# A change to a kernel

A Trainium2 kernel in raw Bass. Each change is traced through the code before it is run; then its result is given, and at the end why.

## The inputs

From the reference program:

~~~python
kernel_name = 'mk_adaln_ffn_d2_seqx_r8_7c649d'
~~~

The reference program's inputs, by name, type and shape:

~~~text
x: float32 [64, 32, 512]
cond_512: float32 [64, 64]
L0_cond_weights: float32 [4, 32, 32, 3]
L0_cond_biases: float32 [4, 32]
L0_cond_mod_w: float32 [4, 32, 64]
L0_cond_mod_b: float32 [4, 32]
L0_ffn_gate_w: float32 [16, 512]
L0_ffn_bias: float32 [16]
L0_ffn_Wg: float32 [16, 256, 512]
L0_ffn_Wu: float32 [16, 256, 512]
L0_ffn_Wd: float32 [16, 512, 256]
L0_ffn_Sg: float32 [256, 512]
L0_ffn_Su: float32 [256, 512]
L0_ffn_Sd: float32 [512, 256]
L1_cond_weights: float32 [4, 32, 32, 3]
L1_cond_biases: float32 [4, 32]
L1_cond_mod_w: float32 [4, 32, 64]
L1_cond_mod_b: float32 [4, 32]
L1_ffn_W_base: float32 [512, 512]
L1_ffn_b_base: float32 [512]
L1_ffn_W_gate: float32 [8, 512]
L1_ffn_A: float32 [8, 16, 512]
L1_ffn_B: float32 [8, 512, 16]
~~~

## The kernel

This version passes the check below. Parts that the changes do not touch are left out, as marked.

~~~python
import numpy as np
from contextlib import ExitStack
import concourse.bass as bass
import concourse.mybir as mybir
P = 128
B, C, L = 64, 32, 512
SPG = P // C
NG = B * C // P
STYLE, LAYERS, TAPS = 64, 4, 3
NTAP = 17
HC = L // P
E0, TOP0, I0 = 16, 4, 256
IC = I0 // P
E1, R1, TOP1 = 8, 16, 2
GU = 2 * I0
NA = E1 + E1 * R1
PACK = HC * (L + NA) + L
DOWN = HC * GU
NPACK = 1 + E0 + 1
TILES = NG * TOP0 + E0
# ... lines 21 to 23 left out
CONV_SCALE = 1.0 / float(np.sqrt(C * TAPS ** 2))
# ... lines 25 to 32 stand in the diff
C_SP = C_P + 1
C_FIRST = C_SP + E0
C_TRI = (C_FIRST + E0 + 7) // 8 * 8
C_ONE = C_TRI + P
C_T = C_ONE + P
C_END = C_T + TILES
def build(nc, a, out):
    F, R, I, U = mybir.dt.float32, mybir.dt.float32r, mybir.dt.int32, mybir.dt.uint32
    ALU, ACT, AX = mybir.AluOpType, mybir.ActivationFunctionType, mybir.AxisListType
    ADD, SUB, MUL = ALU.add, ALU.subtract, ALU.mult
    ds = bass.ds
    ctx = ExitStack()
    with ctx:
        top = [nc.sbuf_base]
        def at(name, shape, dt, offset=None):
            size = int(np.prod(shape[1:])) * 4
            if offset is None:
                offset = (top[0] + 31) // 32 * 32
                top[0] = offset + size
            return nc.alloc_sbuf_tensor_at(name, shape, dt, offset=offset), offset
        def new(name, shape, dt=F):
            return at(name, shape, dt)[0]
        pack, pack_at = at("pack", [P, 4, 2, PACK], R)
        SLOT = 2 * PACK
# ... lines 57 to 68 stand in the diff
        bt.append(new("back_taps1", [P, 2, 12, P], R))
        k3 = new("k3", [P, 2, KM, C])
        edges = new("edges", [P, 2, 2, 3, NG])
        beta = new("beta", [P, 2, NG])
        xrow, xrow_at = at("xrow", [P, 2, L], F)
        crow, crow_at = at("crow", [P, 2, L], F)
        xT = new("xT", [P, 2, 2, HC, P], R)
        tin, tin_at = at("tin", [P, 2, L], F)
        sg, sg_at = at("sg", [P, 2, I0], F)
        z, z_at = at("z", [P, 2, I0], F)
        zT, zT_at = at("zT", [P, 2, 2, IC, P], R)
        ty = at("ty", [P, 2, L], F, crow_at)[0]
        con, con_at = at("con", [P, C_END], F)
        ident = con[:, C_ID:C_ID + P]
# ... lines 83 to 90 stand in the diff
        gateF = new("gateF", [P, HC, E0])
        gateT = new("gateT", [P, 2, HC, E0], R)
# ... lines 93 to 106 left out
        before = new("before", [P, E0])
# ... lines 108 to 113 stand in the diff
        wsum = new("wsum", [P, NG])
# ... lines 115 to 128 left out
        craw, cu, fw = [], [], []
# ... lines 130 to 141 left out
        def ends(name, G, n, first, second):
            make = lambda k, size, off: at(f"{name}_{k}", [P, size * G], F, off)[0]
            e = {"G": G, "x": [make(f"x{k}", 16, first + k * 64 * G) for k in range(n)],
                 "y": make("y", 16, first + n * 64 * G)}
            e["u"] = [make(f"u{h}", 12, second + h * 48 * G) for h in range(2)]
            e["v"] = [make(f"v{h}", 10, second + 96 * G + h * 40 * G) for h in range(2)]
            e["e"] = make("e", 10, second + 176 * G)
            e["o"] = make("o", 8, second + 216 * G)
            e["padded"] = e["x"] + [e["y"]] + e["u"] + e["v"]
# ... lines 151 to 163 stand in the diff
        csum = at("csum", [P, 2, L], F, csum_at)[0]
        assert csum_at + 2 * L * 4 <= rawp_at + 2 * PACK * 4
        def both_ends(rows, u, n):
            flat, q = rows[:, :, :].rearrange("p u l -> p (u l)"), L - n
            cut, first = ((flat[:, 0:2 * q], 0), (flat[:, 2 * n:2 * L], L - 2 * n))[u]
            return cut.rearrange("p (e q) -> p e q", q=q)[:, :, first:first + n]
# ... lines 170 to 182 stand in the diff
        ytok = nc.dram_tensor("token_y", (NG * P, L), F).ap()
        xs = nc.dram_tensor("sorted_x", (ROWS, L), F).ap()
        ys = nc.dram_tensor("tile_y", (TILES * P, L), F).ap()
        x1d = nc.dram_tensor("x1_rows", (NG * P, L), F).ap()
        fw1d = nc.dram_tensor("taps1", (P, NTAP * P), F).ap()
        LAST = 4
        RANK = P
        HT = 3 * P
        def place(package):
            return package % 4
        def hold(eng, semaphore, count):
            eng.wait_ge(semaphore, count)
            eng.nop(nofuse=True)
        def wait(eng, semaphore, count):
            eng.wait_ge(semaphore, count)
        def sem(name):
            return ctx.enter_context(nc.semaphore(name))
# ... lines 200 to 210 left out
        s_dsum = sem("demod_sums")
# ... lines 212 to 215 left out
        s_blank = sem("composite_zeroed")
# ... lines 217 to 226 left out
        s_a3h, s_a3 = sem("a3_high"), sem("a3_ready")
# ... lines 228 to 245 stand in the diff
        s_gate = [sem(f"gate_sums{c}") for c in range(2)]
# ... lines 247 to 250 left out
        s_saved = [sem(f"crow_saved{u}") for u in range(2)]
        s_hot = sem("one_hots")
        s_rank = sem("ranks")
# ... lines 254 to 263 left out
        s_raw = [sem(f"raw_pack_in{u}") for u in range(3)]
        s_pk_hi = sem("pack_high")
        s_pk = sem("pack_ready")
# ... lines 267 to 298 left out
        NB = NG // 2
# ... lines 300 to 304 left out
        def spread(v, n):
# ... lines 306 to 311 stand in the diff
            sp.dma_start(styl[:, :], a["style_t"]).then_inc(s_setup_in[0], 16)
# ... lines 313 to 320 stand in the diff
            sp.dma_start(craw[1][:, :, :], a["conv1"]).then_inc(s_setup_in[2], 16)
            sp.dma_start(modT[:, 1, :, :, :], a["mod_t"][:, 1, :, :, :]).then_inc(s_mod_in, 16)
            sp.dma_start(gateF[:, :, :], a["gate_t"]).then_inc(s_gate_in, 16)
# ... lines 324 to 343 stand in the diff
                sp.dma_start(tin[:, u, :], src[ds(row, P), :]).then_inc(s_tx[u], 16)
            for u in range(2):
                sp.wait_ge(s_saved[u], 16 * NB)
# ... lines 347 to 362 left out
            sp.wait_ge(s_pk, 2 * NPACK)
# ... lines 364 to 370 left out
            def keep_x1(g):
                sp.wait_ge(s_comb, g + 1)
                sp.dma_start(x1d[g * P:(g + 1) * P, :], csum[:, g % 2, :]).then_inc(s_x1s[g % 2], 16)
            def load_x1(g):
# ... lines 375 to 381 stand in the diff
                sp.dma_start(res[:, g % 2, :], x1d[g * P:(g + 1) * P, :]).then_inc(s_res[g % 2], 16)
# ... lines 383 to 391 left out
            sp.wait_ge(s_tdn, NG + TILES)
            sp.dma_start(fw[2][:, :, :].rearrange("p k n -> p (k n)"), fw1d).then_inc(s_fw_in, 16)
            for u in range(2):
                sp.sem_inc(s_out[u], 16)
            for g in range(EARLY_SUMS):
# ... lines 397 to 406 stand in the diff
                    if 0 <= 2 * i - 2 + u < NG:
                        residual(2 * i - 2 + u)
# ... lines 409 to 420 stand in the diff
# ... lines 421 to 424 left out
            for w in range(2):
                ins = act.activation(A3[:, 0, w, :], k3[:, c, :, :].rearrange("p m n -> p (m n)"), ACT.Copy,
                                     scale=scale_of(c, 2, 2 * (n % NB) + w))
# ... lines 428 to 436 left out
        def a1_high(act, n):
            c = n // NB
# ... lines 439 to 474 stand in the diff
            act.wait_ge(s_edges, 1 if c == 0 else 2 + g // PART)
# ... lines 476 to 483 stand in the diff
            act.wait_ge(s_xt[c], g + 1)
            act.activation(xT[:, u, 0, :, :].rearrange("p c t -> p (c t)"), bank[6 + u][:, :], ACT.Copy)\
               .then_inc(s_xth[c], 1)
        def lower(dve, dst, src, scale, high):
            return dve.scalar_tensor_tensor(out=dst, in0=src, scalar=scale, in1=high.bitcast(F), op0=MUL, op1=SUB)
# ... lines 489 to 495 left out
        def a2_low(dve, n):
            c = n // NB
            dve.wait_ge(s_a2h, n + 1)
            for w in range(2):
                flat = lambda p, w=w: A2[:, p, w, :, :].rearrange("p m n -> p (m n)")
                ins = lower(dve, flat(1), bank[2][:, w * 256:w * 256 + 256], scale_of(c, 1, 2 * (n % NB) + w), flat(0))
# ... lines 502 to 529 stand in the diff
            flat = lambda p: xT[:, u, p, :, :].rearrange("p c t -> p (c t)")
            dve.tensor_tensor(flat(1), bank[6 + u][:, :], flat(0).bitcast(F), SUB).then_inc(s_xtl[c], 1)
        def products(pe, dst, terms, start=True, stop=True):
            n = len(terms) * len(PARTS)
            k = 0
            for lhs, rhs in terms:
                for p, q in PARTS:
                    mm = pe.matmul(dst, lhs(p), rhs(q), start=start and k == 0, stop=stop and k == n - 1)
                    k += 1
            return mm
# ... lines 540 to 552 left out
        def back2(pe, n):
# ... lines 554 to 559 left out
            products_into(pe, [(both[:, :, (2 - k) * C:(2 - k + KM) * C], lambda p, k=k: bt[c][:, p, 9 + k, :],
                                lambda q: A3[:, q, :, :]) for k in range(TAPS)]).then_inc(s_p2, 1)
# ... lines 562 to 591 stand in the diff
        def turn_taps(pe, c, first):
            pe.wait_ge(s_fw[c], 1)
            for k in range(3):
                for j in range(4):
                    mm = pe.transpose(bank[first + k][:, j * P:(j + 1) * P], fw[c][:, 4 * k + j, :], ident)
                mm.then_inc(s_turned[c], 1)
        def back_taps_high(act, c, first):
            for k in range(3):
                act.wait_ge(s_turned[c], k + 1)
                act.activation(bt[c][:, 0, 4 * k:4 * k + 4, :].rearrange("p k n -> p (k n)"), bank[first + k][:, :],
                               ACT.Copy).then_inc(s_bth[c], 1)
        def back_taps_low(dve, c, first):
            for k in range(3):
                dve.wait_ge(s_bth[c], k + 1)
                flat = lambda p: bt[c][:, p, 4 * k:4 * k + 4, :].rearrange("p k n -> p (k n)")
                dve.tensor_tensor(flat(1), bank[first + k][:, :], flat(0).bitcast(F), SUB).then_inc(s_bt[c], 1)
# ... lines 608 to 633 left out
        def ends_evict(dve, link, j, stage):
            c, e = min(j, 1), (ends0 if j == 0 else ends1)
            G = e["G"]
# ... lines 637 to 669 left out
        def bias_evict(dve, link, c, stage):
# ... lines 671 to 675 left out
            if stage < 2:
                dve.scalar_tensor_tensor(out=v, in0=bia[:, c, stage + 1, :], scalar=2.0, in1=v,
                                         op0=MUL, op1=ADD).then_inc(s_bias_step, 1)
            else:
                dve.tensor_scalar(beta[:, c, :], v, vec[:, c, 1, 3:4], None, ADD).then_inc(s_bias_step, 1)
# ... lines 681 to 683 left out
        def _(act):
            def squares(c):
                act.wait_ge(s_setup_in[1 + c], 16)
                for lay, src in ((0, 0), (1, 12), (2, 6), (3, 9)):
                    ins = act.activation(csq[c][:, 3 * lay:3 * lay + 3, :], craw[c][:, src:src + 3, :], ACT.Square,
                                         scale=CONV_SCALE)
                ins.then_inc(s_squared, 1)
            def roots(c):
                act.wait_ge(s_dvar, c + 1)
                act.activation(dtmp[:, c, :, :], dem[:, c, :, :], ACT.Sqrt).then_inc(s_root, 1)
            squares(0)
# ... lines 695 to 701 stand in the diff
                act.activation(tg[:, :, :], logit[:, :, :], ACT.Tanh, scale=0.5).then_inc(s_tanh, 1)
            a3_high(act, 0)
# ... lines 704 to 715 stand in the diff
                if n < NB:
# ... lines 717 to 736 stand in the diff
# ... lines 737 to 748 left out
            def rows(h, u):
                act.wait_ge(s_tdn, 2 * h + u + 1)
                act.wait_ge(s_tys[u], 16 * h + 16)
                act.activation(ty[:, u, :], bank[4 + u][:, :], ACT.Copy).then_inc(s_ty, 1)
# ... lines 753 to 788 left out
            def low_high(g):
                u = g % 2
                act.wait_ge(s_ht, g + 1)
                act.activation(hwT[:, u, 0, :], bank[2 + u][:, HT:HT + P], ACT.Copy).then_inc(s_hth, 1)
# ... lines 793 to 795 left out
            for k in range(-2, NB):
# ... lines 797 to 801 left out
                if 0 <= k + 1 < NB:
# ... lines 803 to 812 stand in the diff
                        xt_high_of(act, 1, 2 * i - 2 + u)
                if i < NB:
# ... lines 815 to 821 stand in the diff
                    conv_rows(act, 1, 2 * i + 1)
                if i + 1 < NB:
                    x_high(act, 1, 2 * i + 3)
# ... lines 825 to 832 stand in the diff
            sview = styl[:, :].rearrange("k (g b) -> k b g", b=SPG)
            def styles(c):
                if c:
                    pe.wait_ge(s_mod_in, 16)
                for layer in range(LAYERS):
                    for b in range(SPG):
                        mm = pe.matmul(bank[4 * c][:, layer * NG:(layer + 1) * NG], modT[:, c, layer, b, :],
                                       sview[:, b, :], start=b == 0, stop=b == SPG - 1)
                mm.then_inc(s_sty, 1)
            def demods(c):
# ... lines 843 to 846 left out
                mm.then_inc(s_dsum, 1)
# ... lines 848 to 858 left out
            def ranks(i, b, cols=(RANK, RANK + E0)):
                pe.wait_ge(s_hot, i + 1)
                for u in range(2):
                    dst = bank[b][:, cols[u]:cols[u] + E0]
                    pe.matmul(dst, con[:, C_TRI:C_TRI + P], picked[:, u, :], start=True, stop=False)
                    if u == 1:
                        pe.matmul(dst, con[:, C_ONE:C_ONE + P], picked[:, 0, :], start=False, stop=False)
                    mm = pe.matmul(dst, con[:, C_ONE:C_ONE + P], before[:, :], start=False, stop=True)
                mm.then_inc(s_rank, 1)
# ... lines 868 to 877 left out
            for u in range(2):
                back0(pe, u)
# ... lines 880 to 886 stand in the diff
                n = i + 1
                if n < NB:
                    if n == 1:
                        pe.wait_ge(s_bt[1], 3)
# ... lines 891 to 916 stand in the diff
# ... lines 917 to 925 left out
            def turn(h, u):
# ... lines 927 to 929 left out
                mm.then_inc(s_txt, 1)
# ... lines 931 to 1065 left out
        def forward_taps(eng, c, link):
# ... lines 1067 to 1102 left out
            eng.tensor_copy(k_(5), d_(0)).then_inc(s_k3[c], 1)
        @block.vector
        def _(dve):
            count = [0]
            def link(ins):
                count[0] += 1
                ins.then_inc(s_chain, 1)
# ... lines 1110 to 1117 stand in the diff
            for t_ in ends0["padded"]:
                dve.memset(t_[:, :], 0.0)
            dve.memset(before[:, :], 0.0)
# ... lines 1121 to 1126 stand in the diff
                link(tt(qv[:, :, 0, :], qv[:, :, 0, :], qv[:, :, 1, :], ADD))
                link(tt(qv[:, :, 0, :], qv[:, :, 0, :], qv[:, :, 2, :], ADD))
            def styles(c):
# ... lines 1130 to 1135 left out
                tt(dtmp[:, c, :, :], mod_s[:, c, :, :], mod_s[:, c, :, :], MUL).then_inc(s_sq, 1)
# ... lines 1137 to 1232 left out
            x_low(dve, 0, 1)
            tap_sums(1)
# ... lines 1235 to 1242 stand in the diff
            dve.wait_ge(s_gate_in, 48)
# ... lines 1244 to 1247 left out
            for i in range(NB):
# ... lines 1249 to 1254 left out
                if n + 1 < NB:
# ... lines 1256 to 1278 stand in the diff
            last_logits, last_choose, last_place = routing[NB - 1]
# ... lines 1280 to 1404 left out
            def late1(i):
# ... lines 1406 to 1449 left out
                def result(u):
                    dve.wait_ge(s_sum, 2 * i + u + 1)
                    dve.wait_ge(s_out[u], 16 * i + 16)
# ... lines 1453 to 1458 stand in the diff
# ... lines 1459 to 1462 left out
                if 0 <= k + 1 < NB:
# ... lines 1464 to 1470 stand in the diff
                    x_low(dve, 1, k - 4)
                if k > 4:
                    ends_evict(dve, link, 1, k - 5)
            for i in range(NB + 2):
                if i == 0:
                    ends_evict(dve, link, 1, 3)
                if 0 < i <= NB:
                    largest, likeliest, weigh, rank_low, _ = late1(i - 1)
                    for u in range(2):
# ... lines 1480 to 1485 stand in the diff
                if 0 < i <= NB:
# ... lines 1487 to 1494 left out
                for g in SUMS.get(i, ()):
# ... lines 1496 to 1501 stand in the diff
                if i + 1 < NB:
                    x_low(dve, 1, 2 * i + 3)
        @block.gpsimd
        def _(pool):
            count = [0]
            def link(ins):
# ... lines 1508 to 1551 stand in the diff
                    if i:
                        hold(pool, s_scat[u], 16 * TOP0 * i)
                    hold(pool, s_saved[u], 16 * i + 16)
                    pool.dma_start(prow[:, u, :], xtok[g * P:(g + 1) * P, :]).then_inc(s_pool_in[u], 16)
                hold(pool, s_slots, i + 2)
                for u in range(2):
                    g = 2 * i + u
                    hold(pool, s_pool_in[u], 16 * i + 16)
                    for k in range(TOP0):
                        pool.indirect_dma_start(out=xs,
# ... lines 1562 to 1567 stand in the diff
            scatters(NB - 1)
# ... lines 1569 to 1576 left out
            for m in range(4, NPACK):
                through = pool.value_load(tab[0:1, 2, m - 4:m - 3], min_val=NG, max_val=NG + TILES)
                hold(pool, s_tdn, through)
                split_pack(m)
# ... lines 1581 to 1587 stand in the diff
                hold(pool, s_cx[u], 16 * (g // 2 + 1))
                hold(pool, s_gsh[u], 16 * (g // 2 + 1))
# ... lines 1590 to 1596 left out
            pool.wait_ge(s_tdn, NG + TILES)
# ... lines 1598 to 1600 left out
            for u in range(2):
                pool.wait_ge(s_tys[u], 16 * ((NG + TILES) // 2 + 1))
# ... lines 1603 to 1683 left out
~~~

## The check

Each version is built for the chip and then run in the instruction-level simulator with its race detector on. The run must end, and the outputs must be finite and agree with the reference within bounds. A version can fail by a data race, a semaphore race, a deadlock, NaN or inf, wrong values, a read of memory that it has not written, or a refusal by the build. The simulator fills memory that was never written with NaN and refuses most reads of bytes that still belong to an earlier tile.

## Change 1, to the kernel above

~~~diff
--- before.py
+++ after.py
@@ -25,8 +25,12 @@
 EPS = 1e-8
 BLUR = 0.125
 KM, K2, K1, K0 = 6, 8, 7, 9
-REACH = 4
-XW = L + 2 * REACH
+REACH, PH = 2, L // 2
+XW = PH + 2 * REACH
+STEPS5 = 5
+INNER = PH - 3
+PART2 = 2 * C
+TAPROW = (K0 + 2) * PART2
 C_ID = 0
 C_E = P
 C_P = C_E + E0
@@ -57,12 +61,12 @@
         slot0, slot1, slot2, slot3 = [pack_at + k * SLOT * 4 for k in range(4)]
         top[0] = slot3
         bt = [new("back_taps0", [P, 2, 12, P], R)]
-        xin, xin_at = at("xin", [P, 2, 2, XW], R)
+        xin, xin_at = at("xin", [P, 2, 2, 2, XW], R)
         A2 = new("A2", [P, 2, 2, K2, C], R)
         A1 = new("A1", [P, 2, 2, K1 * C], R)
         top[0] = max(top[0], slot3 + SLOT * 4)
         rawp, rawp_at = at("rawp", [P, 2, PACK], F)
-        kernel0, kernel0_at = at("composite", [P, 2, 2, K0, P], R)
+        kernel0, kernel0_at = at("composite", [P, 2, 2, STEPS5, 2, 2 * PART2], R)
         raw1, _ = at("raw1", [P, PACK], F, kernel0_at)
         raws = [rawp[:, 0, :], raw1[:, :], rawp[:, 1, :]]
         A3 = new("A3", [P, 2, 2, KM * C], R)
@@ -83,8 +87,6 @@
         vec = new("vec", [P, 2, 2, LAYERS])
         styl = new("styl", [STYLE, B])
         mod_s = new("mod_s", [P, 2, LAYERS, NG])
-        dem = new("dem", [P, 2, LAYERS, NG])
-        dtmp = new("dtmp", [P, 2, LAYERS, NG])
         scl = new("scl", [P, 2, LAYERS, NG])
         bia = new("bia", [P, 2, LAYERS, NG])
         edge = new("edge", [P, 2, NG])
@@ -108,6 +110,8 @@
         rank = new("rank", [P, 2, E0])
         slotf = new("slotf", [P, 2, TOP0])
         prow, prow_at = at("prow", [P, 2, L], F)
+        dem = at("dem", [P, 2, LAYERS, NG], F, prow_at)[0]
+        dtmp = at("dtmp", [P, 2, LAYERS, NG], F, prow_at + 2 * LAYERS * NG * 4)[0]
         counts = new("counts", [P, E0])
         plan = new("plan", [P, 10, E0])
         plani = new("plani", [P, 2, E0], I)
@@ -151,13 +155,16 @@
             return e, first + (n + 1) * 64 * G, second + 248 * G
         ends0, e0_end, e0_all = ends("ends0", NG, 1, tin_at, tin_at + 2 * 64 * NG)
         csq.append(at("csq1", [P, 12, P], F, e0_all)[0])
+        kernels0 = at("kernels0", [P, 2, TAPROW], R, e0_all)[0]
+        assert 2 * TAPROW <= 12 * P
         assert e0_all + 12 * P * 4 <= zT_at + 2 * 2 * IC * P * 4
-        EARLY, PART = 10, 4
-        kernels1 = [at("kernels1a", [P, EARLY, 2, K0, C], R, slot0)[0],
-                    at("kernels1b", [P, NG - EARLY, 2, K0, C], R, slot2)[0]]
-        after0, after2 = slot0 + EARLY * 2 * K0 * C * 4, slot2 + (NG - EARLY) * 2 * K0 * C * 4
-        fw.append(at("fw1_again", [P, NTAP, P], F, after2)[0])
-        ends1, e1_end, e1_all = ends("ends1", PART, NG // PART, after0, after2 + NTAP * P * 4)
+        EARLY, PART = 8, 4
+        kernels1 = [at("kernels1a", [P, EARLY, TAPROW], R, slot0)[0],
+                    at("kernels1b", [P, NG - EARLY, TAPROW], R, slot2)[0]]
+        after0, after2 = slot0 + EARLY * TAPROW * 4, slot2 + (NG - EARLY) * TAPROW * 4
+        fw.append(at("fw1_again", [P, NTAP, P], F, slot3)[0])
+        assert slot3 + NTAP * P * 4 <= xin_at
+        ends1, e1_end, e1_all = ends("ends1", PART, NG // PART, after0, after2)
         assert e1_end <= slot1 and e1_all <= slot3
         gath = at("gath", [P, 2, TOP0 + 1, L], F, rawp_at)[0]
         csum_at = rawp_at + 2 * (TOP0 + 1) * L * 4
@@ -170,13 +177,15 @@
         low = at("low", [P, 2, NA], F, con_at + C_TRI * 4)[0]
         assert 2 * NA <= C_END - C_TRI
         res = at("res", [P, 2, L], F, tin_at)[0]
-        hw = at("hw", [P, 2, P], F, z_at)[0]
+        hw = at("hw", [P, 2, P], F, zT_at + 2 * 2 * P * 4)[0]
+        xrow_b = at("xrow_b", [P, 2, L], F, sg_at)[0]
+        assert sg_at + 2 * L * 4 <= zT_at
         hwT = at("hwT", [P, 2, 2, P], R, zT_at)[0]
         yo = at("yo", [P, 2, L], F, prow_at)[0]
         hot_all = at("hot_all", [P, NG, TOP0, E0], F, kernel0_at + PACK * 4)[0]
         zero = at("zero", [P, L], F, xrow_at + L * 4)[0]
         cmp_t = at("cmp_t", [1, TILES, E0], F, kernel0_at + PACK * 4)[0]
-        assert TILES * E0 <= 4 * K0 * P - PACK
+        assert TILES * E0 <= 4 * STEPS5 * 4 * PART2 - PACK
         assert top[0] <= nc.sbuf_usable_end, (top[0], nc.sbuf_usable_end)
         bank = [ctx.enter_context(nc.psum_tensor(f"bank{k}", [P, 512], F)) for k in range(8)]
         xtok = nc.dram_tensor("token_x", (NG * P, L), F).ap()
@@ -228,18 +237,20 @@
         s_p2, s_a2h, s_a2 = sem("a2_sums"), sem("a2_high"), sem("a2_ready")
         s_p1, s_a1h, s_a1 = sem("a1_sums"), sem("a1_high"), sem("a1_ready")
         s_p0, s_a0h, s_a0 = sem("a0_sums"), sem("a0_high"), sem("a0_ready")
-        s_placed = sem("kernel_placed")
+        s_placed = [[sem(f"kernel_placed{c}{u}") for u in range(2)] for c in range(2)]
         s_xends = sem("x_ends_ready")
         s_ends = sem("ends_sums")
         s_endsv = sem("ends_evicted")
         s_edges = sem("edges_ready")
         s_blank1 = sem("ends_zeroed")
         s_ranked = sem("ranks_read")
-        s_x = [[sem(f"x_loaded{c}{u}") for u in range(2)] for c in range(2)]
+        s_x0 = sem("x_loaded")
+        s_x1 = [sem(f"x1_loaded{u}") for u in range(2)]
         s_xh = [sem(f"x_high{c}") for c in range(2)]
         s_xl = [sem(f"x_low{c}") for c in range(2)]
         s_conv = [sem(f"conv_bank{c}") for c in range(2)]
         s_crow = [sem(f"crow_ready{c}") for c in range(2)]
+        s_crowv = [sem(f"crow_second_half_ready{c}") for c in range(2)]
         s_xt = [sem(f"xt_bank{c}") for c in range(2)]
         s_xth = [sem(f"xt_high{c}") for c in range(2)]
         s_xtl = [sem(f"xt_low{c}") for c in range(2)]
@@ -306,6 +317,28 @@
             return v.rearrange("p (a g) -> p a g", a=1).broadcast_to([P, n, v.shape[-1]])
         def byG(t, n, G):
             return t.rearrange("p (n g) -> p n g", g=G)
+        def compact(c, g):
+            if c == 0:
+                return kernels0[:, g % 2, :]
+            return kernels1[0][:, g, :] if g < EARLY else kernels1[1][:, g - EARLY, :]
+        def taps_of(c, g, part):
+            return compact(c, g)[:, PART2 + part:PART2 + K0 * PART2:2]
+        def place_kernel(eng, c, g):
+            u = g % 2
+            if g > 1:
+                eng.wait_ge(s_conv[c], g - 1)
+            else:
+                eng.wait_ge(s_blank, 1 + c)
+            hold(eng, s_a0, NG * c + g + 1)
+            for pair in range(2):
+                for b in range(2):
+                    src = compact(c, g)[(2 * pair + b) * C:(2 * pair + b + 1) * C, :]
+                    for q in range(2):
+                        first = (1 - q) * PART2
+                        eng.dma_start(kernel0[64 * q + C * b:64 * q + C * b + C, u, pair, :, b, :].bitcast(F),
+                                      src[:, first:first + STEPS5 * 2 * PART2]
+                                      .rearrange("p (d n) -> p d n", d=STEPS5).bitcast(F))\
+                           .then_inc(s_placed[c][u], 16)
         @block.sync
         def _(sp):
             sp.dma_start(vec[:, :, :, :], a["vecs"]).then_inc(s_setup_in[0], 16)
@@ -313,8 +346,11 @@
             sp.dma_start(modT[:, 0, :, :, :], a["mod_t"][:, 0, :, :, :]).then_inc(s_setup_in[0], 16)
             sp.dma_start(craw[0][:, :, :], a["conv0"]).then_inc(s_setup_in[1], 16)
             sp.dma_start(con[:, :], a["consts"]).then_inc(s_const, 16)
-            for g in range(2):
-                sp.dma_start(xrow[:, g, :], a["x"][g]).then_inc(s_x[0][g], 16)
+            def both_phases(dst, rows, loaded):
+                for q in range(2):
+                    sp.dma_start(dst[64 * q:64 * q + 64, :, 0:L - q], rows.rearrange("(a p) l -> p a l", a=2)[:, :, q:L])\
+                      .then_inc(loaded, 16)
+            both_phases(xrow, a["x"][0], s_x0)
             by_row = a["x"].rearrange("g p l -> p g l")
             for e, cols in enumerate((slice(0, 7), slice(L - 7, L))):
                 sp.dma_start(x_ends[:, e, :, :], by_row[:, :, cols]).then_inc(s_ends_in, 16)
@@ -324,20 +360,25 @@
             sp.dma_start(gbias[:, :], a["gate_bias"]).then_inc(s_gate_in, 16)
             sp.dma_start(bb[:, :], a["base_bias"]).then_inc(s_gate_in, 16)
             def load_x(g):
-                sp.wait_ge(s_xl[0], g - 1)
-                sp.dma_start(xrow[:, g % 2, :], a["x"][g]).then_inc(s_x[0][g % 2], 16)
+                sp.wait_ge(s_xl[0], g)
+                both_phases(xrow, a["x"][g], s_x0)
             def keep_crow(g):
                 sp.wait_ge(s_crow[0], g + 1)
+                sp.wait_ge(s_crowv[0], g + 1)
                 sp.dma_start(xtok[g * P:(g + 1) * P, :], crow[:, g % 2, :]).then_inc(s_saved[g % 2], 16)
+            load_x(1)
+            load_x(2)
             for u in range(2):
-                load_x(2 + u)
+                place_kernel(sp, 0, u)
             sp.wait_ge(s_fw[1], 1)
             sp.dma_start(fw1d, fw[1][:, :, :].rearrange("p k n -> p (k n)")).then_inc(s_fw_out, 16)
             for i in range(NB):
                 for u in range(2):
+                    if 2 * i + 3 + u < NG:
+                        load_x(2 * i + 3 + u)
                     keep_crow(2 * i + u)
-                    if 2 * i + 4 + u < NG:
-                        load_x(2 * i + 4 + u)
+                    if i + 1 < NB:
+                        place_kernel(sp, 0, 2 * i + 2 + u)
             def load(h, u, src, row, free=True):
                 if free:
                     sp.wait_ge(s_txt, 2 * h + u - 1)
@@ -375,7 +416,7 @@
                 sp.wait_ge(s_x1s[g % 2], 16 * (g // 2 + 1))
                 if g > 1:
                     sp.wait_ge(s_xl[1], g - 1)
-                sp.dma_start(xrow[:, g % 2, :], x1d[g * P:(g + 1) * P, :]).then_inc(s_x[1][g % 2], 16)
+                both_phases((xrow, xrow_b)[g % 2], x1d[g * P:(g + 1) * P, :], s_x1[g % 2])
             def residual(g):
                 sp.wait_ge(s_x1s[g % 2], 16 * (g // 2 + 1))
                 sp.wait_ge(s_fin, g + 1)
@@ -397,10 +438,13 @@
                 summed(g)
                 if g < 2:
                     load_x1(g)
+                    place_kernel(sp, 1, g)
             for i in range(NB + 2):
                 for u in range(2):
                     if 2 * i + 2 + u < NG:
                         load_x1(2 * i + 2 + u)
+                if i + 1 < NB:
+                    place_kernel(sp, 1, 2 * i + 2)
                 for g in SUMS.get(i, ()):
                     summed(g)
                 for u in range(2):
@@ -409,12 +453,12 @@
                 for u in range(2):
                     if 0 <= 2 * i - 4 + u < NG:
                         store_out(2 * i - 4 + u)
+                if i + 1 < NB:
+                    place_kernel(sp, 1, 2 * i + 3)
             for u in range(2):
                 sp.wait_ge(s_out[u], 16 * (NB + 1))
         def blocks(c, g):
             return [slice(b * C, (b + 1) * C) for b in range(SPG)]
-        def compact(g):
-            return kernels1[0][:, g, :, :, :] if g < EARLY else kernels1[1][:, g - EARLY, :, :, :]
         def scale_of(c, layer, g):
             return scl[:, c, layer, g:g + 1]
         def a3_high(act, n):
@@ -439,36 +483,34 @@
             act.wait_ge(s_p1, n + 1)
             act.wait_ge(s_p0, 2 * n)
             for w in range(2):
-                ins = act.activation(A1[:, 0, w, :], bank[3][:, w * 256:w * 256 + K1 * C],
-                                     ACT.Copy, scale=scale_of(c, 0, 2 * (n % NB) + w))
-            ins.then_inc(s_a1h, 1)
-        def a0_high0(act, g):
-            u = g % 2
-            act.wait_ge(s_p0, g + 1)
-            act.wait_ge(s_conv[0], g - 1) if g > 1 else act.wait_ge(s_blank, 1)
-            for b, rows in enumerate(blocks(0, g)):
-                ins = act.activation(kernel0[rows, u, 0, :, rows],
-                                     bank[4 + u][rows, 0:K0 * C].rearrange("p (n m) -> p n m", m=C), ACT.Copy,
-                                     scale=mod_s[rows, 0, 0, g:g + 1])
-            ins.then_inc(s_a0h, 1)
-        def a0_high1(act, g):
-            act.wait_ge(s_p0, NG + g + 1)
-            act.activation(compact(g)[:, 0, :, :].rearrange("p n m -> p (n m)"), bank[4 + g % 2][:, 0:K0 * C], ACT.Copy,
-                           scale=mod_s[:, 1, 0, g:g + 1]).then_inc(s_a0h, 1)
-        def place_kernel(act, g):
-            u = g % 2
-            act.wait_ge(s_a0, NG + g + 1)
-            act.wait_ge(s_conv[1], g - 1) if g > 1 else act.wait_ge(s_blank, 2)
-            for rows in blocks(1, g):
-                ins = act.activation(kernel0[rows, u, :, :, rows].rearrange("p h n m -> p (h n) m"),
-                                     compact(g)[rows, :, :, :].rearrange("p h n m -> p (h n) m").bitcast(F), ACT.Copy)
-            ins.then_inc(s_placed, 1)
+                act.activation(A1[:, 0, w, :], bank[3][:, w * 256:w * 256 + K1 * C],
+                               ACT.Copy, scale=scale_of(c, 0, 2 * (n % NB) + w)).then_inc(s_a1h, 1)
+        def a0_high(act, c, g):
+            act.wait_ge(s_p0, c * NG + g + 1)
+            if c == 0 and g > 1:
+                act.wait_ge(s_placed[0][g % 2], 128 * (g // 2))
+            act.activation(taps_of(c, g, 0), bank[4 + g % 2][:, 0:K0 * C], ACT.Copy,
+                           scale=mod_s[:, c, 0, g:g + 1]).then_inc(s_a0h, 1)
+        def x_rows(c, g):
+            return xrow if c == 0 or g % 2 == 0 else xrow_b
         def x_high(act, c, g):
             u = g % 2
-            act.wait_ge(s_x[c][u], 16 * (g // 2 + 1))
+            if c == 0:
+                act.wait_ge(s_x0, 32 * (g + 1))
+            else:
+                act.wait_ge(s_x1[u], 32 * (g // 2 + 1))
             if g > 1:
                 act.wait_ge(s_conv[c], g - 1)
-            act.activation(xin[:, u, 0, REACH:REACH + L], xrow[:, u, :], ACT.Copy).then_inc(s_xh[c], 1)
+            act.activation(xin[:, u, 0, :, REACH:REACH + PH], x_rows(c, g)[:, :, 0:L:2], ACT.Copy).then_inc(s_xh[c], 1)
+        def conv_pieces(c, g, pair, move):
+            u = g % 2
+            for b in range(2):
+                rows = slice((2 * pair + b) * C, (2 * pair + b + 1) * C)
+                for p in range(2):
+                    ins = move(crow[rows, u, 4 - p:4 - p + 2 * INNER - 1:2],
+                               bank[u][(2 * b + p) * C:(2 * b + p + 1) * C, pair * PH + 2 - p:pair * PH + 2 - p + INNER],
+                               scl[rows, c, 3, g:g + 1], beta[rows, c, g:g + 1])
+            return ins
         def conv_rows(act, c, g):
             u = g % 2
             act.wait_ge(s_conv[c], g + 1)
@@ -476,8 +518,7 @@
             if c == 0 and g > 1:
                 act.wait_ge(s_saved[u], 16 * (g // 2))
                 act.wait_ge(s_xt[0], g - 1)
-            act.activation(crow[:, u, 3:L - 3], bank[u][:, 3:L - 3], ACT.Identity,
-                           scale=scl[:, c, 3, g:g + 1], bias=beta[:, c, g:g + 1])
+            conv_pieces(c, g, 0, lambda out_, in_, scale, bias: act.activation(out_, in_, ACT.Identity, scale=scale, bias=bias))
             act.activation(both_ends(crow, u, 3), edges[:, c, :, :, g], ACT.Copy).then_inc(s_crow[c], 1)
         def xt_high_of(act, c, g):
             u = g % 2
@@ -502,28 +543,27 @@
             ins.then_inc(s_a2, 1)
         def a1_low(dve, n):
             c = n // NB
-            dve.wait_ge(s_a1h, n + 1)
             for w in range(2):
-                ins = lower(dve, A1[:, 1, w, :], bank[3][:, w * 256:w * 256 + K1 * C],
-                            scale_of(c, 0, 2 * (n % NB) + w), A1[:, 0, w, :])
-            ins.then_inc(s_a1, 1)
-        def a0_low0(dve, g):
-            u = g % 2
-            dve.wait_ge(s_a0h, g + 1)
-            for rows in blocks(0, g):
-                ins = lower(dve, kernel0[rows, u, 1, :, rows],
-                            bank[4 + u][rows, 0:K0 * C].rearrange("p (n m) -> p n m", m=C),
-                            mod_s[rows, 0, 0, g:g + 1], kernel0[rows, u, 0, :, rows])
-            ins.then_inc(s_a0, 1)
-        def a0_low1(dve, g):
-            dve.wait_ge(s_a0h, NG + g + 1)
-            flat = lambda p: compact(g)[:, p, :, :].rearrange("p n m -> p (n m)")
-            lower(dve, flat(1), bank[4 + g % 2][:, 0:K0 * C], mod_s[:, 1, 0, g:g + 1], flat(0)).then_inc(s_a0, 1)
+                dve.wait_ge(s_a1h, 2 * n + w + 1)
+                lower(dve, A1[:, 1, w, :], bank[3][:, w * 256:w * 256 + K1 * C],
+                      scale_of(c, 0, 2 * (n % NB) + w), A1[:, 0, w, :]).then_inc(s_a1, 1)
+        def a0_low(dve, c, g):
+            dve.wait_ge(s_a0h, c * NG + g + 1)
+            lower(dve, taps_of(c, g, 1), bank[4 + g % 2][:, 0:K0 * C], mod_s[:, c, 0, g:g + 1],
+                  taps_of(c, g, 0)).then_inc(s_a0, 1)
         def x_low(dve, c, g):
             u = g % 2
             dve.wait_ge(s_xh[c], g + 1)
-            part = lambda p: xin[:, u, p, REACH:REACH + L]
-            dve.tensor_tensor(part(1), xrow[:, u, :], part(0).bitcast(F), SUB).then_inc(s_xl[c], 1)
+            part = lambda p: xin[:, u, p, :, REACH:REACH + PH]
+            dve.tensor_tensor(part(1), x_rows(c, g)[:, :, 0:L:2], part(0).bitcast(F), SUB).then_inc(s_xl[c], 1)
+        def conv_rows_v(dve, c, g):
+            u = g % 2
+            dve.wait_ge(s_conv[c], g + 1)
+            if c == 0 and g > 1:
+                dve.wait_ge(s_saved[u], 16 * (g // 2))
+                dve.wait_ge(s_xt[0], g - 1)
+            conv_pieces(c, g, 1, lambda out_, in_, scale, bias: dve.tensor_scalar(out_, in_, scale, bias, MUL, ADD))\
+                .then_inc(s_crowv[c], 1)
         def xt_low_of(dve, c, g):
             u = g % 2
             dve.wait_ge(s_xth[c], g + 1)
@@ -562,30 +602,35 @@
         def back1(pe, n):
             c = n // NB
             pe.wait_ge(s_a2, n + 1)
-            pe.wait_ge(s_a1, n)
+            pe.wait_ge(s_a1, 2 * n)
             both = bank[3][:, :].rearrange("p (w m n) -> p w m n", w=2, n=C)
             products_into(pe, [(both[:, :, 2 + h - k:6 + h - k, :], lambda p, k=k, h=h: bt[c][:, p, 7 - 2 * k + h, :],
                                 lambda q, h=h: A2[:, q, :, h::2, :]) for h in range(2) for k in range(TAPS)])\
                 .then_inc(s_p1, 1)
         def back0(pe, g):
             c, u = g // NG, g % 2
-            pe.wait_ge(s_a1, g // 2 + 1)
+            pe.wait_ge(s_a1, g + 1)
             if g > 1:
                 pe.wait_ge(s_a0, g - 1)
             products_into(pe, [(bank[4 + u][:, (2 - k) * C:(2 - k + K1) * C], lambda p, k=k: bt[c][:, p, k, :],
                                 lambda q: A1[:, q, u, :]) for k in range(TAPS)]).then_inc(s_p0, 1)
         def apply(pe, c, g):
             u = g % 2
-            pe.wait_ge(s_a0, g + 1) if c == 0 else pe.wait_ge(s_placed, g + 1)
+            pe.wait_ge(s_placed[c][u], 128 * (g // 2 + 1))
             pe.wait_ge(s_xl[c], g + 1)
             if g > 1:
                 pe.wait_ge(s_crow[c], g - 1)
-            products(pe, bank[u][:, :],
-                     [(lambda p, n=n: kernel0[:, u, p, n, :], lambda q, n=n: xin[:, u, q, 2 * REACH - n:2 * REACH - n + L])
-                      for n in range(K0)]).then_inc(s_conv[c], 1)
+                pe.wait_ge(s_crowv[c], g - 1)
+            for pair in range(2):
+                mm = products(pe, bank[u][:, pair * PH:(pair + 1) * PH],
+                              [(lambda p, d=d: kernel0[:, u, pair, d, :, :].rearrange("k b n -> k (b n)")[:, p::2],
+                                lambda q, d=d: xin[:, u, q, pair, 2 * REACH - d:2 * REACH - d + PH])
+                               for d in range(STEPS5)])
+            mm.then_inc(s_conv[c], 1)
         def turn_rows(pe, c, g):
             u = g % 2
             pe.wait_ge(s_crow[c], g + 1)
+            pe.wait_ge(s_crowv[c], g + 1)
             for j in range(HC):
                 mm = pe.transpose(bank[6 + u][:, j * P:(j + 1) * P], crow[:, u, j * P:(j + 1) * P], ident)
             mm.then_inc(s_xt[c], 1)
@@ -695,7 +740,6 @@
             roots(0)
             back_taps_high(act, 0, 1)
             x_high(act, 0, 0)
-            x_high(act, 0, 1)
             act.wait_ge(s_scales, 1)
             def gate_tanh(i):
                 act.wait_ge(s_logit, i + 1)
@@ -704,12 +748,13 @@
             squares(1)
             a2_high(act, 0)
             a3_high(act, 1)
+            x_high(act, 0, 1)
             a1_high(act, 0)
             roots(1)
             act.wait_ge(s_const, 16)
             act.activation(warm[:, 0:1], ident[:, 0:1], ACT.Tanh)
             for u in range(2):
-                a0_high0(act, u)
+                a0_high(act, 0, u)
             back_taps_high(act, 1, 1)
             for i in range(NB):
                 n = i + 1
@@ -717,20 +762,21 @@
                     a2_high(act, n)
                 if n + 1 < NB:
                     a3_high(act, n + 1)
+                if n < NB:
+                    x_high(act, 0, 2 * i + 2)
+                    a1_high(act, n)
                 conv_rows(act, 0, 2 * i)
                 if i > 0:
                     for u in range(2):
                         xt_high_of(act, 0, 2 * i - 2 + u)
                 if n < NB:
-                    x_high(act, 0, 2 * i + 2)
-                    a1_high(act, n)
+                    a0_high(act, 0, 2 * n)
+                    x_high(act, 0, 2 * i + 3)
                 conv_rows(act, 0, 2 * i + 1)
                 if i > 0:
                     gate_tanh(i - 1)
                 if n < NB:
-                    for u in range(2):
-                        a0_high0(act, 2 * n + u)
-                    x_high(act, 0, 2 * i + 3)
+                    a0_high(act, 0, 2 * n + 1)
             for u in range(2):
                 xt_high_of(act, 0, NG - 2 + u)
             gate_tanh(NB - 1)
@@ -803,10 +849,9 @@
                     a1_high(act, n + 1)
                 if k >= 0:
                     for u in range(2):
-                        a0_high1(act, 2 * k + u)
+                        a0_high(act, 1, 2 * k + u)
                 if k in (4, 5):
                     x_high(act, 1, k - 4)
-                    place_kernel(act, k - 4)
             for i in range(NB + 1):
                 if i > 0:
                     for u in range(2):
@@ -815,7 +860,6 @@
                     conv_rows(act, 1, 2 * i)
                 if i + 1 < NB:
                     x_high(act, 1, 2 * i + 2)
-                    place_kernel(act, 2 * i + 2)
                 if i > 0:
                     exponents(i - 1)
                 if i < NB:
@@ -825,8 +869,6 @@
                 if i > 0:
                     for u in range(2):
                         low_high(2 * i - 2 + u)
-                if i + 1 < NB:
-                    place_kernel(act, 2 * i + 3)
         @block.tensor
         def _(pe):
             pe.wait_ge(s_setup_in[0], 48)
@@ -880,7 +922,7 @@
             ends_sums(pe, 0, 3)
             pe.wait_ge(s_pads, 1)
             pe.wait_ge(s_a2, 1)
-            pe.wait_ge(s_a1, 1)
+            pe.wait_ge(s_a1, 2)
             turn_taps(pe, 1, 1)
             bias_sums(pe, 1, 0)
             for i in range(NB):
@@ -891,26 +933,27 @@
                     back2(pe, n)
                 if i == 0:
                     bias_sums(pe, 1, 1)
+                if i > 1:
+                    ranks(i - 2, 3, (224, 480))
                 apply(pe, 0, 2 * i)
                 if i == 0:
                     bias_sums(pe, 1, 2)
                 if i == 1:
                     pe.wait_ge(s_bias_step, 8)
-                if i > 1:
-                    ranks(i - 2, 3, (224, 480))
+                if n < NB:
+                    if i > 1:
+                        pe.wait_ge(s_ranked, i - 1)
+                    back1(pe, n)
                 if i > 0:
                     for u in range(2):
                         turn_rows(pe, 0, 2 * i - 2 + u)
                 if n < NB:
-                    if i > 1:
-                        pe.wait_ge(s_ranked, i - 1)
-                    back1(pe, n)
+                    back0(pe, 2 * n)
                 apply(pe, 0, 2 * i + 1)
                 if i > 0:
                     gate(i - 1)
                 if n < NB:
-                    for u in range(2):
-                        back0(pe, 2 * n + u)
+                    back0(pe, 2 * n + 1)
             ranks(NB - 2, 3, (224, 480))
             for u in range(2):
                 turn_rows(pe, 0, NG - 2 + u)
@@ -1110,8 +1153,8 @@
                 dve.wait_ge(s_chain, count[0])
             tt, ts = dve.tensor_tensor, dve.tensor_scalar
             def clear_pads():
-                for n in (0, REACH + L):
-                    v = xin[:, :, :, n:n + REACH].rearrange("p u h n -> p (u h) n")
+                for n in (0, REACH + PH):
+                    v = xin[:, :, :, :, n:n + REACH].rearrange("p u h a n -> p (u h a) n")
                     ins = dve.memset(v.bitcast(F), 0.0)
                 link(ins)
                 dve.tensor_copy(tg[:, 0, 0:1], nil[:, :]).then_inc(s_pads, 1)
@@ -1121,6 +1164,9 @@
             dve.memset(nil[:, :], 0.0).then_inc(s_zero, 1)
             dve.wait_ge(s_zero, 1)
             clear_pads()
+            def around(taps):
+                for n in (0, (K0 + 1) * PART2):
+                    dve.memset(taps[:, :, n:n + PART2].bitcast(F), 0.0)
             def square_sums(c):
                 dve.wait_ge(s_squared, c + 1)
                 qv = csq[c][:, :, :].rearrange("p (l k) n -> p l k n", k=3)
@@ -1235,8 +1281,10 @@
             scales(1)
             bias_evict(dve, link, 0, 2)
             ends_evict(dve, link, 0, 2)
+            dve.wait_ge(s_dsum, 2)
+            around(kernels0)
             for u in range(2):
-                a0_low0(dve, u)
+                a0_low(dve, 0, u)
             ends_evict(dve, link, 0, 3)
             back_taps_low(dve, 1, 1)
             bias_evict(dve, link, 1, 0)
@@ -1256,23 +1304,25 @@
                     a3_low(dve, n + 1)
                 if i > 1:
                     routing[i - 2][2](3, (224, 480))
-                if i > 0:
-                    for u in range(2):
-                        xt_low_of(dve, 0, 2 * i - 2 + u)
                 if n < NB:
                     x_low(dve, 0, 2 * i + 2)
                     if i == 0:
                         bias_evict(dve, link, 1, 2)
                     a1_low(dve, n)
+                conv_rows_v(dve, 0, 2 * i)
+                if i > 0:
+                    for u in range(2):
+                        xt_low_of(dve, 0, 2 * i - 2 + u)
+                if n < NB:
+                    a0_low(dve, 0, 2 * n)
+                    x_low(dve, 0, 2 * i + 3)
+                conv_rows_v(dve, 0, 2 * i + 1)
                 if i > 0:
                     logits()
                 if n < NB:
-                    for u in range(2):
-                        a0_low0(dve, 2 * n + u)
+                    a0_low(dve, 0, 2 * n + 1)
                 if i > 0:
                     choose()
-                if n < NB:
-                    x_low(dve, 0, 2 * i + 3)
             routing[NB - 2][2](3, (224, 480))
             for u in range(2):
                 xt_low_of(dve, 0, NG - 2 + u)
@@ -1453,6 +1503,8 @@
                     dve.wait_ge(s_bias, 2 * i + u + 1)
                     tt(yo[:, u, :], bank[4 + u][:, :], res[:, u, :], ADD).then_inc(s_fin, 1)
                 return largest, likeliest, weigh, rank_low, result
+            for t_ in kernels1:
+                around(t_)
             a3_low(dve, NB)
             for k in range(-2, NB):
                 n = NB + k
@@ -1464,7 +1516,7 @@
                     a1_low(dve, n + 1)
                 if k >= 0:
                     for u in range(2):
-                        a0_low1(dve, 2 * k + u)
+                        a0_low(dve, 1, 2 * k + u)
                 if k >= 0:
                     combine(k)
                 if k in (4, 5):
@@ -1480,6 +1532,8 @@
                         xt_low_of(dve, 1, 2 * i - 2 + u)
                 if i + 1 < NB:
                     x_low(dve, 1, 2 * i + 2)
+                if i < NB:
+                    conv_rows_v(dve, 1, 2 * i)
                 if i > 1:
                     for u in range(2):
                         late1(i - 2)[4](u)
@@ -1496,6 +1550,8 @@
                     combine(g)
                 if i in ENDS:
                     ends_evict(dve, link, ENDS[i], 3)
+                if i < NB:
+                    conv_rows_v(dve, 1, 2 * i + 1)
                 if 0 < i <= NB:
                     for u in range(2):
                         rank_low(u)
@@ -1508,44 +1564,52 @@
                 count[0] += 1
                 ins.then_inc(s_pchain, 1)
                 pool.wait_ge(s_pchain, count[0])
-            pool.memset(kernel0[:, :, :, :, :].rearrange("p u h n m -> p (u h n m)").bitcast(F), 0.0)\
+            pool.memset(kernel0[:, :, :, :, :, :].rearrange("p u a d b n -> p (u a d b n)").bitcast(F), 0.0)\
                 .then_inc(s_blank, 1)
             pool.wait_ge(s_setup_in[2], 16)
             forward_taps(pool, 1, link)
             pool.wait_ge(s_dsum, 2)
             def whole(number):
                 return a["packs"][number:number + 1, :, :].rearrange("a p n -> p (a n)")
-            PIECES = 8
-            SLICES = [slice(k * PACK // PIECES, (k + 1) * PACK // PIECES) for k in range(PIECES)]
             RAW = [0, 2, 0] + [m % 3 for m in range(3, NPACK)]
+            EARLY_PACKS, PIECES = 3, 4
+            done = [0]
             def load_pack(m):
                 pool.dma_start(raws[RAW[m]], whole(m)).then_inc(s_raw[RAW[m]], 16)
+            def split_piece(m, cols, ready=False):
+                pool.tensor_copy(pack[:, place(m), 0, cols], raws[RAW[m]][:, cols]).then_inc(s_pk_hi, 1)
+                done[0] += 1
+                pool.wait_ge(s_pk_hi, done[0])
+                ins = pool.tensor_tensor(pack[:, place(m), 1, cols], raws[RAW[m]][:, cols],
+                                         pack[:, place(m), 0, cols].bitcast(F), SUB)
+                if ready:
+                    ins.then_inc(s_pk, 2)
+            def piece(n, pieces):
+                return slice(n * PACK // pieces, (n + 1) * PACK // pieces)
+            def raw_in(m):
+                hold(pool, s_raw[RAW[m]], 16 * (RAW[:m].count(RAW[m]) + 1))
             def split_pack(m):
-                hold(pool, s_raw[RAW[m]], 16 * (RAW[:m].count(RAW[m]) + 1))
-                for k, cols in enumerate(SLICES):
-                    pool.tensor_copy(pack[:, place(m), 0, cols], raws[RAW[m]][:, cols]).then_inc(s_pk_hi, 1)
-                for k, cols in enumerate(SLICES):
-                    pool.wait_ge(s_pk_hi, PIECES * m + k + 1)
-                    ins = pool.tensor_tensor(pack[:, place(m), 1, cols], raws[RAW[m]][:, cols],
-                                             pack[:, place(m), 0, cols].bitcast(F), SUB)
-                    if (k + 1) % (PIECES // 2) == 0:
-                        ins.then_inc(s_pk, 1)
+                raw_in(m)
+                for n in range(2):
+                    split_piece(m, piece(n, 2), n == 1)
                 pool.wait_ge(s_pk, 2 * m + 2)
             load_pack(0)
             load_pack(1)
             pool.wait_ge(s_edges, 1)
-            split_pack(0)
-            load_pack(2)
             pool.wait_ge(s_bias_step, 8)
-            split_pack(1)
-            load_pack(5)
             pool.wait_ge(s_rsum, 2)
             pool.wait_ge(s_squared, 2)
             pool.wait_ge(s_fw_out, 16)
             pool.wait_ge(s_k3[1], 1)
             pool.wait_ge(s_bt[1], 3)
-            split_pack(2)
-            load_pack(3)
+            def early_piece(k):
+                m, n = k // PIECES, k % PIECES
+                if n == 0:
+                    raw_in(m)
+                split_piece(m, piece(n, PIECES), n == PIECES - 1)
+                if n == PIECES - 1:
+                    pool.wait_ge(s_pk, 2 * m + 2)
+                    load_pack((2, 5, 3)[m])
             def scatters(i):
                 for u in range(2):
                     g = 2 * i + u
@@ -1562,6 +1626,13 @@
                                                 out_offset=bass.IndirectOffsetOnAxis(ap=slot[:, g, k:k + 1], axis=0),
                                                 in_=prow[:, u, :], in_offset=None).then_inc(s_scat[u], 16)
             for i in range(NB - 1):
+                for u in range(2):
+                    if 2 * i + u < EARLY_PACKS * PIECES:
+                        pool.wait_ge(s_xl[0], 2 * i + 3 + u)
+                        early_piece(2 * i + u)
+                if i > 1:
+                    scatters(i - 2)
+            for i in (NB - 3, NB - 2):
                 scatters(i)
             pool.wait_ge(s_conv[0], NG)
             load_pack(4)
@@ -1581,7 +1652,7 @@
                 if m + 3 < NPACK:
                     load_pack(m + 3)
             pool.wait_ge(s_yslot, 1)
-            pool.memset(kernel0[:, :, :, :, :].rearrange("p u h n m -> p (u h n m)").bitcast(F), 0.0)\
+            pool.memset(kernel0[:, :, :, :, :, :].rearrange("p u a d b n -> p (u a d b n)").bitcast(F), 0.0)\
                 .then_inc(s_blank, 1)
             def add_shared(g):
                 u = g % 2
~~~

### Trace

1. Hunks in order.
 - Constants: `REACH=2`, `PH=256`, `XW=260`, `STEPS5=5`, `INNER=253`, `PART2=64`, `TAPROW=704`.
 - `xin` gains a pair dimension. `kernel0` becomes `[P,2,2,5,2,128]`. `dem`/`dtmp` alias `prow`.
 - `kernels0` aliases `csq1`. `kernels1`, `fw1_again` and `ends1` move; `hw` moves and `xrow_b` appears.
 - Semaphores: `s_placed[c][u]`, `s_x0`, `s_x1[u]`, `s_crowv[c]`; `s_a1h` and `s_a1` now count per `w`.
 - SP: `both_phases` loads, and `place_kernel` as eight DMAs.
 - ACT and DVE: `a0_*`, `x_*` and a `conv_rows` split in two. PE: new `apply`, reordered loop.
 - DVE: `clear_pads`, `around`. Pool: pack splitting in pieces, `scatters` delayed by two.

2. Space and overlaps. `PACK` is 4*(512+136)+512 = 3104, so a slot is 24832 bytes. `kernels1a` is 8*704*4 = 22528, and its `ends1` part adds 1280, giving 23808. The slot2 part adds 992, giving 23520. `fw1_again` is 8704 bytes, under the 12288 of `bt[0]` before `xin`. `kernels0` is 1408 floats against 1536. `xrow_b` ends exactly at `zT_at` (2048+2048 = 4096). `hw` sits at `zT_at+2048`, after `hwT`. `cmp_t` needs 1280 of 5120-3104 = 2016. Every formed bound holds.

3. Is the convolution algebra right? Row 64q+32b holds x[2j+q]. Its weights start at `(1-q)*PART2`, so step d, output phase p has tap 2d+p-q. The moving slice starts at `2*REACH-d`, so j = t+2-d. Position plus tap minus 4 is 2t+p, the wanted output. `conv_pieces` reads column 2-p+j and writes 4-p+2j, which is 2(2-p+j)+p. Last columns are 508 (p=0) and 507 (p=1); `both_ends` fills 0..2 and 509..511. Taps -1 and 9 fall in the two 64-wide pads that `around` zeroes. This closes.

4. Is anything read unwritten? Phase 1 loads columns 0..510 only; `x_rows(c,g)[:, :, 0:L:2]` ends at 510. A placement ends at 64+640 = 704, the row width. Off-diagonal blocks of `kernel0` are zeroed by Pool, and `place_kernel` waits `s_blank` 1+c. `xin` pads are columns 0..1 and 258..259, which `clear_pads` covers.

5. Placement counts. Eight DMAs of 16 make 128; `apply` waits `128 * (g // 2 + 1)`. g=0: 128; g=8: 640; g=15: 1024. The next placement of that parity waits `s_conv` at g-1, after the earlier apply, so no two groups fill one count together. `kernels0` is overwritten only after `s_placed[0][g%2]` reaches `128 * (g // 2)`. The `s_a0` hold covers both the ACT half and the DVE half of the taps.

6. x loads share `s_x0`. `load_x(g)` waits `s_xl[0]` at g, which follows `x_high(g-1)` and its wait of 32g. Only one group is in flight, and `xrow` has been read by both engines. In stage 1, `xrow` and `xrow_b` each wait `s_xl[1]` at g-1.

7. Does the startup deadlock? `x_high(0,1)` now follows `a2_high(0)` and `a3_high(1)`. DVE has `x_low(dve, 0, 1)`, `tap_sums(1)`, `scales(1)` adjacent. `scales(1)` needs `roots(1)`, after `a1_high(0)`, so the low parts it depends on must already lie before that `x_low`. `load_x(1)` needs only `x_low(0,0)`. The edge closes.

8. Loop i=0. SP places g=0,1. PE runs apply(0), back1(1), back0(2), apply(1), back0(3). ACT waits `s_conv` 1 for x_high(2), then does a1_high(1). DVE follows with x_low(2), a1_low(1), conv_rows_v(0), a0_low(2), x_low(3), conv_rows_v(1). SP load_x(3) needs `s_xl` 3, place(2) needs `s_a0` 3, load_x(4) needs 4. At i=4, PE issues ranks(2) before apply(8), back1 waits `s_ranked` 3, and DVE reads ranks before x_low(10). At i=7 the loads beyond 15 and the a1/a0 work are guarded off. No cycle.

9. Does `ranks` now write bank 3 over live data? back0(2i+1) of the previous trip waited `s_a1` 2i+2, which is both halves of the current bank-3 sums. This closes it.

10. `s_a1` units: back1 waits 2n; back0 waits g+1, which is w = g%2 of n = g//2; the pre-loop wait is 2. Consistent.

11. Bank sharing. ACT reads columns 0..255 of `bank[u]` while DVE reads 256..511, over all four quadrants, both released by `s_conv`. Likewise a1_low w=0 may read bank 3 beside a1_high w=1. The Trainium skill's PSUM page says ScalarE and VectorE reads of one bank and quadrant collide on the chip. Both accesses are reads, so no bytes are in conflict. PE overwrites `bank[u]` only after `s_crow` and `s_crowv`. Whether the simulator's detector flags a read against a read cannot be settled from the printed lines; this stays the open risk.

12. crow writers. ACT writes rows 0..63 inner and all rows' ends; DVE writes rows 64..127 inner: disjoint. Readers `turn_rows` and `keep_crow` wait both semaphores. Reuse at stage 0 waits `s_saved` and `s_xt`; at stage 1 `xt_low_of` precedes `conv_rows_v` on DVE, and its `s_xth` follows `s_xt`.

13. `scl` and `beta` on DVE are own-engine scalars. `ends_evict` stages with `link` waits follow `bias_evict(...,0,2)` before the first use, closing the stale-scalar hazard named in the skill's VectorE page.

14. `around(kernels1)` writes slots 0 and 2, where package 16 (place 0) may still be read by late down products. `around` has no wait of its own, and the DVE lines that precede it are left out. `xin` pads lie in slot 3 and also need rezeroing after the packages, so some DVE wait there is likely, but it is not printed. By contrast `around(kernels0)` waits `s_dsum` 2, the last reader of `csq1`.

15. Pool. Twelve early pieces run at i=0..5, with the last wait `s_xl[0]` 14 of 16. `done` follows `s_pk_hi` through both piece sizes. `s_pk` gains 2 per pack, so waits at 2m+2 hold. Scatters run 0..4, then 5, 6, then 7. `dem` is consumed before the first `prow` load. All earlier release waits are kept, before the first piece.

16. Stage 1 on SP. place(1,g) in the early sums follows `keep_x1(g)`, hence combine(g), before which DVE has run a0_low for g. place(2i+2) waits conv 2i+1 and place(2i+3) waits conv 2i+2; both applies depend only on earlier placements. No cycle.

17. Weighing. No certain fault is found. The riskiest new access is the paired read of `bank[u]`; its later overwrite is closed by `pe.wait_ge(s_crowv[c], g - 1)`, while simultaneous reads remain a possible objection. Second is `around(kernels1)`. The forecast is a pass, with a race as the main alternative.

Verdict before the run: it passes the check (chance of passing: 66 in 100).

### Result

The version failed with a data race.

~~~text
PsumBankConflict: PSUM bank conflict (core 0): DVE READ(bank3) and the earlier Activation READ(bank3) both use PSUM bank 3, partitions 0-31, and nothing orders them: the earlier instruction is Activation instruction #22 and engine DVE is only synchronized with Activation instructions through #21.
Prior Instruction I-1036 : ACT Activation out=[dt.float32r@A1_53_set+224:[[896, 128], [1, 224]]] in=[dt.float32@bank3_set+256:[[512, 128], [1, 224]], 0, dt.float32@scl_74_set+1:[[128, 128], [1, 1]], 0] func=ActivationFunctionType.Copy  update:S[a1_high]++1
Current Instruction I-5913 : DVE TensorScalarPtr wait:S[a1_high]>=1 out=[dt.float32r@A1_53_set+448:[[896, 128], [1, 224]]] in=[dt.float32@bank3_set:[[512, 128], [1, 224]], dt.float32@scl_74_set:[[128, 128], [1, 1]], dt.float32@A1_53_set:[[896, 128], [1, 224]]] op0=AluOpType.mult reverse0=False op1=AluOpType.subtract reverse1=False apply_transpose=False is_tensor_scalar_addr=False is_scalar_tensor_tensor=True is_tensor_tensor_scan=False negate_second_output=False  update:S[a1_ready]++1
~~~

## Trying a fix

Step 11 found it: I-5913, `a1_low` w=0, waits `a1_high`>=1, while I-1036, Activation #22, `a1_high` w=1, still reads bank 3; synchronization ends at #21. DVE must wait for both halves. `conv_rows_v` beside `conv_rows` needs the same order on `bank[u]`, through `s_crow`.

~~~diff
--- before.py
+++ after.py
@@ -545,5 +545,5 @@
             c = n // NB
             for w in range(2):
-                dve.wait_ge(s_a1h, 2 * n + w + 1)
+                dve.wait_ge(s_a1h, 2 * n + 2)
                 lower(dve, A1[:, 1, w, :], bank[3][:, w * 256:w * 256 + K1 * C],
                       scale_of(c, 0, 2 * (n % NB) + w), A1[:, 0, w, :]).then_inc(s_a1, 1)
@@ -560,4 +560,5 @@
             u = g % 2
             dve.wait_ge(s_conv[c], g + 1)
+            dve.wait_ge(s_crow[c], g + 1)
             if c == 0 and g > 1:
                 dve.wait_ge(s_saved[u], 16 * (g // 2))
~~~

Both ACT reads now end before DVE reads the bank, and PE still overwrites only after DVE. `s_a1` keeps its units. The new `s_crow` wait needs only ACT work whose DVE inputs come earlier: in stage 0 by the printed order, in stage 1 likely, since `exponents(i - 1)` rests on lines left out. `around(kernels1)` remains a possible hidden race. A pass is more likely than not. Chance of passing: 66 in 100.

The patched version passed the check.

The run confirms the patch in the simulator; it was not run on a chip. It cures the fault and keeps the half-by-half steps of `s_a1`, but gives up the overlap of ACT and DVE on bank 3 and on `bank[u]`; the `s_crow` wait also covers the edge copy, which does not read that bank. No run tested that hunk alone. "By the printed order" goes too far: `back1` waits `s_a2`, and the DVE call of `a2_low` in that loop is left out.

## Why change 1 failed

The skill's PSUM page gives the rule: two engines on one bank and 32-partition quadrant collide, reads against reads and disjoint columns included. Before the change, `a1_high` incremented once, after the last `w`, and `a1_low` waited `n + 1`; ACT alone evacuated `bank[u]`. A chip would be harmed where the two reads overlap in time: the page measured this pairing to raise `PSUM_COLLISION`, and colliding readers mostly to get wrong data.

The trace in hindsight. Step 11 went wrong. It found both pairs and cited the page, then wrote "Both accesses are reads, so no bytes are in conflict" and left it as a question about the detector. The page's rule goes by bank and quadrant, not bytes. Step 10 checked only the `s_a1` counts. Step 17 then named the `bank[u]` overlap the riskiest access and closed only the later overwrite, which does not order the two reads.

Step 7 argued in a circle ("must already lie before that `x_low`"). Step 14 left `around(kernels1)` as a second risk; the patched version keeps those lines and passed the simulator. The space and placement numbers recount correctly.

To carry over. When a change splits one semaphore step into per-half steps, or divides the evacuation of a PSUM bank between ACT and DVE, list the quadrants each engine touches at once. Reads of one bank and quadrant by two engines need an order even at disjoint columns.
